# Spreading the per-batch value projection and the second batch's first statistics over the first attention loop

A Trainium2 kernel in raw Bass, reviewed for correctness before it was run.

## The reference

~~~python
import numpy as np
import jax
import jax.numpy as jnp
def _softmax(x, axis=-1):
    return jax.nn.softmax(x, axis=axis)
def _gelu(x):
    return jax.nn.gelu(x, approximate=True)
def _silu(x):
    return jax.nn.silu(x)
def _sigmoid(x):
    return jax.nn.sigmoid(x)
def _layernorm(x, axis=-1, eps=1e-05):
    m = jnp.mean(x, axis=axis, keepdims=True)
    v = jnp.var(x, axis=axis, keepdims=True)
    return (x - m) / jnp.sqrt(v + eps)
def _scatter_add(tgt, idx, src, axis=0):
    return tgt.at[idx].add(src)
def _segment_sum(src, seg, n):
    return jax.ops.segment_sum(src, seg, n)
kernel_name = 'mk_flamingo_gated_d1_seqx_r4_84fd6c'
def setup_inputs(seed: int=0):
    np.random.seed(seed)
    _w = jnp.asarray
    def _rec_inputs():
        import jax
        import jax.numpy as jnp
        _rk = jax.random.key(seed)
        x = -0.0003929 + 0.9999 * jax.random.normal(jax.random.fold_in(_rk, 1), (4, 1024, 256), jnp.float32)
        _lenS = 1024 - jax.random.randint(jax.random.fold_in(_rk, 7), (4,), 0, max(1, 1024 // 4) + 1, jnp.int32)
        _lenS2 = 77 - jax.random.randint(jax.random.fold_in(_rk, 8), (4,), 0, max(1, 77 // 4) + 1, jnp.int32)
        _ctx_768P = jax.random.normal(jax.random.fold_in(_rk, 11), (4, 16, 192), jnp.float32)
        _ctx_768c = jax.random.dirichlet(jax.random.fold_in(_rk, 511), 0.3 * jnp.ones((16,), jnp.float32), (4, 77))
        _ctx_768t = jnp.einsum('bsk,bkd->bsd', _ctx_768c, _ctx_768P)
        _ctx_768t = _ctx_768t * jax.lax.rsqrt(jnp.mean(jnp.square(_ctx_768t)) + 1e-12) * 0.953939
        ctx_768 = -7.36909e-05 + 0.999899 * (_ctx_768t + 0.3 * jax.random.normal(jax.random.fold_in(_rk, 611), (4, 77, 192), jnp.float32))
        _g = jax.random.normal(jax.random.fold_in(_rk, 9001), (2, 1), jnp.float32)
        _g = jnp.sign(_g) * jnp.maximum(jnp.abs(_g), 1.0) + (_g == 0) * 1.0
        g_xattn = _g[0]
        g_ffn = _g[1]
        return (x, ctx_768, g_xattn, g_ffn)
    x, ctx_768, g_xattn, g_ffn = _rec_inputs()
    def _L0_xattn_setup():
        import jax, jax.numpy as jnp
        import numpy as np
        EPS = 1e-05
        def layernorm(x, g, b):
            mu = jnp.mean(x, axis=-1, keepdims=True)
            var = jnp.mean(jnp.square(x - mu), axis=-1, keepdims=True)
            return (x - mu) * jax.lax.rsqrt(var + EPS) * g + b
        key = jax.random.key(seed)
        ks = jax.random.split(key, 12)
        B, L1, L2 = (8, 512, 512)
        D1, D2, E = (256, 192, 256)
        s1, s2, se = (D1 ** (-0.5), D2 ** (-0.5), E ** (-0.5))
        return {'modality1': jax.random.normal(ks[0], (B, L1, D1), jnp.float32), 'modality2': jax.random.normal(ks[1], (B, L2, D2), jnp.float32), 'ln1_g': jnp.ones((D1,), jnp.float32), 'ln1_b': jnp.zeros((D1,), jnp.float32), 'ln2_g': jnp.ones((D2,), jnp.float32), 'ln2_b': jnp.zeros((D2,), jnp.float32), 'Wq': jax.random.normal(ks[2], (D1, E), jnp.float32) * s1, 'bq': jax.random.normal(ks[3], (E,), jnp.float32) * 0.01, 'Wk': jax.random.normal(ks[4], (D2, E), jnp.float32) * s2, 'bk': jax.random.normal(ks[5], (E,), jnp.float32) * 0.01, 'Wv': jax.random.normal(ks[6], (D2, E), jnp.float32) * s2, 'bv': jax.random.normal(ks[7], (E,), jnp.float32) * 0.01, 'Wo': jax.random.normal(ks[8], (E, D1), jnp.float32) * se, 'bo': jax.random.normal(ks[9], (D1,), jnp.float32) * 0.01}
    _L0_xattn_all = _L0_xattn_setup()
    _L0_xattn_in = {k: v for k, v in _L0_xattn_all.items() if k in ('ln1_g', 'ln1_b', 'ln2_g', 'ln2_b', 'Wq', 'bq', 'Wk', 'bk', 'Wv', 'bv', 'Wo', 'bo')}
    del _L0_xattn_all
    def _L0_ffn_setup():
        import jax, jax.numpy as jnp
        import numpy as np
        B, S, D, H, E = (2, 512, 256, 1024, 8)
        TOP_K = 2
        key = jax.random.key(seed)
        ks = jax.random.split(key, 5)
        scale = 0.02
        return {'x': jax.random.normal(ks[0], (B, S, D), dtype=jnp.float32), 'gate_w': jax.random.normal(ks[1], (D, E), dtype=jnp.float32) * scale, 'gate_b': jnp.zeros((E,), dtype=jnp.float32), 'w1': jax.random.normal(ks[2], (E, D, H), dtype=jnp.float32) * scale, 'b1': jnp.zeros((E, H), dtype=jnp.float32), 'w2': jax.random.normal(ks[3], (E, H, D), dtype=jnp.float32) * scale, 'b2': jnp.zeros((E, D), dtype=jnp.float32)}
    _L0_ffn_all = _L0_ffn_setup()
    _L0_ffn_in = {k: v for k, v in _L0_ffn_all.items() if k in ('gate_w', 'gate_b', 'w1', 'b1', 'w2', 'b2')}
    del _L0_ffn_all
    return {'x': x, 'ctx_768': ctx_768, 'g_xattn': g_xattn, 'g_ffn': g_ffn, 'L0_xattn_ln1_g': _L0_xattn_in['ln1_g'], 'L0_xattn_ln1_b': _L0_xattn_in['ln1_b'], 'L0_xattn_ln2_g': _L0_xattn_in['ln2_g'], 'L0_xattn_ln2_b': _L0_xattn_in['ln2_b'], 'L0_xattn_Wq': _L0_xattn_in['Wq'], 'L0_xattn_bq': _L0_xattn_in['bq'], 'L0_xattn_Wk': _L0_xattn_in['Wk'], 'L0_xattn_bk': _L0_xattn_in['bk'], 'L0_xattn_Wv': _L0_xattn_in['Wv'], 'L0_xattn_bv': _L0_xattn_in['bv'], 'L0_xattn_Wo': _L0_xattn_in['Wo'], 'L0_xattn_bo': _L0_xattn_in['bo'], 'L0_ffn_gate_w': _L0_ffn_in['gate_w'], 'L0_ffn_gate_b': _L0_ffn_in['gate_b'], 'L0_ffn_w1': _L0_ffn_in['w1'], 'L0_ffn_b1': _L0_ffn_in['b1'], 'L0_ffn_w2': _L0_ffn_in['w2'], 'L0_ffn_b2': _L0_ffn_in['b2']}
def reference(x, ctx_768, g_xattn, g_ffn, L0_xattn_ln1_g, L0_xattn_ln1_b, L0_xattn_ln2_g, L0_xattn_ln2_b, L0_xattn_Wq, L0_xattn_bq, L0_xattn_Wk, L0_xattn_bk, L0_xattn_Wv, L0_xattn_bv, L0_xattn_Wo, L0_xattn_bo, L0_ffn_gate_w, L0_ffn_gate_b, L0_ffn_w1, L0_ffn_b1, L0_ffn_w2, L0_ffn_b2):
    import jax
    import jax.numpy as jnp
    def _L0_xattn_ref(modality1, modality2, ln1_g, ln1_b, ln2_g, ln2_b, Wq, bq, Wk, bk, Wv, bv, Wo, bo):
        import jax, jax.numpy as jnp
        import numpy as np
        EPS = 1e-05
        def layernorm(x, g, b):
            mu = jnp.mean(x, axis=-1, keepdims=True)
            var = jnp.mean(jnp.square(x - mu), axis=-1, keepdims=True)
            return (x - mu) * jax.lax.rsqrt(var + EPS) * g + b
        E = Wq.shape[1]
        scaling = E ** (-0.5)
        x1 = layernorm(modality1, ln1_g, ln1_b)
        x2 = layernorm(modality2, ln2_g, ln2_b)
        q = x1 @ Wq + bq
        k = x2 @ Wk + bk
        v = x2 @ Wv + bv
        scores = jnp.einsum('bqe,bke->bqk', q, k) * scaling
        attn = jax.nn.softmax(scores, axis=-1)
        ctx = jnp.einsum('bqk,bke->bqe', attn, v)
        return ctx @ Wo + bo
    def _L0_ffn_ref(x, gate_w, gate_b, w1, b1, w2, b2):
        import jax, jax.numpy as jnp
        import numpy as np
        B, S, D, H, E = (2, 512, 256, 1024, 8)
        TOP_K = 2
        gate_logits = jnp.einsum('bsd,de->bse', x, gate_w) + gate_b
        gate_weights = jax.nn.softmax(gate_logits, axis=-1)
        topk_values, topk_indices = jax.lax.top_k(gate_weights, TOP_K)
        hidden = jax.nn.relu(jnp.einsum('bsd,edh->bseh', x, w1) + b1)
        expert_out = jnp.einsum('bseh,ehd->bsed', hidden, w2) + b2
        sel = jnp.take_along_axis(expert_out, topk_indices[..., None], axis=2)
        return jnp.sum(topk_values[..., None] * sel, axis=2)
    x = x + jnp.tanh(g_xattn[0]) * _L0_xattn_ref(_layernorm(x, axis=-1), ctx_768, L0_xattn_ln1_g, L0_xattn_ln1_b, L0_xattn_ln2_g, L0_xattn_ln2_b, L0_xattn_Wq, L0_xattn_bq, L0_xattn_Wk, L0_xattn_bk, L0_xattn_Wv, L0_xattn_bv, L0_xattn_Wo, L0_xattn_bo)
    x = x + jnp.tanh(g_ffn[0]) * _L0_ffn_ref(_layernorm(x, axis=-1), L0_ffn_gate_w, L0_ffn_gate_b, L0_ffn_w1, L0_ffn_b1, L0_ffn_w2, L0_ffn_b2)
    return x
_drawn_inputs = setup_inputs
def setup_inputs(seed=0):
    import zlib
    import numpy as np
    out = dict(_drawn_inputs(seed))
    spreads = {'L0_xattn_ln1_g': (1.0, 0.2),
     'L0_xattn_ln1_b': (0.0, 0.489),
     'L0_xattn_ln2_g': (1.0, 0.2),
     'L0_xattn_ln2_b': (0.0, 0.1),
     'L0_ffn_gate_b': (0.0, 0.361),
     'L0_ffn_b1': (0.0, 0.789),
     'L0_ffn_b2': (0.0, 0.358)}
    factors = {'L0_xattn_bq': 34.138, 'L0_xattn_bk': 64.0, 'L0_xattn_bv': 8.0, 'L0_xattn_bo': 7.398}
    for name, (base, spread) in spreads.items():
        noise = np.random.default_rng([zlib.crc32(name.encode()), seed]).standard_normal(out[name].shape)
        drawn = base * np.exp(spread * noise) if base else spread * noise
        out[name] = jnp.asarray(drawn.astype(out[name].dtype))
    for name, factor in factors.items():
        out[name] = (out[name] * factor).astype(out[name].dtype)
    return out
~~~

## The kernel before

This version passed the check below.

Parts that the change does not touch are left out, as marked.

~~~python
import concourse.bass as bass
from concourse import mybir
from contextlib import ExitStack
def gated_attention_and_routed_experts(
    nc, x, ctx_768, g_xattn, g_ffn, ln1_g, ln1_b, ln2_g, ln2_b, Wq, bq, Wk, bk, Wv, bv, Wo, bo,
    gate_w, gate_b, w1, b1, w2, b2, out,
):
    F32, F16, I32, U32 = mybir.dt.float32, mybir.dt.float16, mybir.dt.int32, mybir.dt.uint32
    U8 = mybir.dt.uint8
    ALU = mybir.AluOpType
    ACT = mybir.ActivationFunctionType
    AX = mybir.AxisListType
    ds = bass.ds
    P = 128
    B, L, D = x.shape
    _, LC, DC = ctx_768.shape
    E, _, H = w1.shape
    KO = 2
    T = L // P
    NT = B * T
    ND = D // P
    NH = H // P
    NC = B * LC
    DC2 = DC - P
    N = B * L
    S = (KO * N + E * (P - 1)) // P
    FULL = [max(0, -(-(KO * L * (b + 1) - E * (P - 1)) // P)) for b in range(B)]
    GC, TC = D, D + E
    XW = D + E + 1
    EPS = 1e-5
    SCALE = float(Wq.shape[1]) ** -0.5
    EB = 2
    NB = 2
    AT = {2: 1, 3: 17}
    CNT = {1: 0, 2: 14, 3: 30}
    DX, LX = D + E, LC + E
    U = 4
    NHB = NH // 2
    NA = 4 * NH + 2 * NH
# ... lines 40 to 43 left out
    xs = nc.dram_tensor("xs", (E * N + P, XW), F32, kind="Internal").ap()
    with ExitStack() as ctx:
        def sb(name, shape, dt=F32):
            return ctx.enter_context(nc.sbuf_tensor(name, shape, dt))
        def sem(name):
            return ctx.enter_context(nc.semaphore(name))
        hid = ctx.enter_context(nc.psum_tensor("hid", [P, 2 * H], F32))
        bank = [hid[:, i * 512:(i + 1) * 512] for i in range(4)]
        bank += [ctx.enter_context(nc.psum_tensor(f"bank{i}", [P, 512], F32)) for i in range(4, 8)]
# ... lines 53 to 56 left out
        RAW = ND * H + NH * D
# ... lines 58 to 96 left out
        gates_in = sb("gates_in", [P, 2])
        tg = sb("tg", [P, 2])
        ln1c = sb("ln1c", [P, 2 * ND])
        ln1s = sb("ln1s", [P, ND])
# ... lines 101 to 114 left out
        KT = [scr(NC), scr(NC)]
# ... lines 116 to 122 left out
        VT = [sc2[:, 4 * D:4 * D + NC], sc2[:, 4 * D + NC:4 * D + 2 * NC]]
        sc3 = w1h[:, (E - EB) * ND * H:E * ND * H].bitcast(F32)
        Wq_s = sc3[:, 0:ND * D].rearrange("p (c d) -> p c d", c=ND)
        so = ND * D
        Wo_s = sc3[:, so:so + ND * DX].rearrange("p (c d) -> p c d", c=ND)
        so += ND * DX
        ln2r = sc3[:, so:so + 2 * DC].rearrange("p (c d) -> p c d", c=2)
        so += 2 * DC
        bor = sc3[:, so:so + DX]
        so += DX
        b1row = sc3[0:E * NH, so:so + P]
        assert so + P <= EB * ND * H // 2
# ... lines 135 to 146 left out
        KQ = [sb(f"KQ{c}", [P, B, LX]) for c in range(ND)]
        cst = sb("cst", [P, NC])
        VO = sb("VO", [P, B * DX])
        adr = VO[96:97, 0:E * NA].bitcast(I32).rearrange("p (e n) -> p e n", e=E)
        xb = [sb(f"xb{i}", [P, T, DX]) for i in range(2)]
        xext = sb("xext", [P, T, XW])
        pr = [sb(f"pr{i}", [P, LC]) for i in range(4)]
# ... lines 154 to 247 left out
        s_b1k = sem("s_b1k")
        s_tanh = sem("s_tanh")
        s_ln1 = sem("s_ln1")
        s_cst2 = sem("s_cst2")
# ... lines 252 to 263 left out
        s_vt = sem("s_vt")
        s_vtc = sem("s_vtc")
        s_u = sem("s_u")
        s_woT = sem("s_woT")
# ... lines 268 to 270 left out
        s_wog = sem("s_wog")
        s_wogc = sem("s_wogc")
        s_km = sem("s_km")
        s_kmc = sem("s_kmc")
# ... lines 275 to 277 left out
        s_cp = sem("s_cp")
        s_cc = sem("s_cc")
        s_vo = sem("s_vo")
        s_voc = sem("s_voc")
        s_vob = sem("s_vob")
        s_st = sem("s_st")
        s_mv = sem("s_mv")
# ... lines 285 to 334 left out
        s_lo1 = sem("s_lo1")
        s_gg = sem("s_gg")
        s_inve = sem("s_inve")
        s_b1e = sem("s_b1e")
        s_pow = sem("s_pow")
        s_pn = sem("s_pn")
        s_nmr = sem("s_nmr")
        s_diag = sem("s_diag")
        s_rest = sem("s_rest")
        s_restc = sem("s_restc")
        g_ix = sem("g_ix")
        g_T = sem("g_T")
        g_xT = sem("g_xT")
        g_mm1 = sem("g_mm1")
        g_tb = sem("g_tb")
        g_hb = sem("g_hb")
        g_hh = sem("g_hh")
        g_hl = sem("g_hl")
        g_mm2 = sem("g_mm2")
        g_y1 = sem("g_y1")
        g_q = sem("g_q")
        g_y2 = sem("g_y2")
        g_out = sem("g_out")
        s_raw = [sem(f"s_raw{k}") for k in range(6)]
        g_xg = [sem(f"g_xg{u}") for u in range(U)]
        def tile_tokens(ap, b):
            return ap[ds(b * L, L), :].rearrange("(p i) d -> p i d", p=P)
        x_rows = x.rearrange("b l d -> (b l) d")
        out_rows = out.rearrange("b l d -> (b l) d")
        w1_v = w1.rearrange("e (c p) h -> p (e c) h", p=P)
        w2_v = w2.rearrange("e (c p) d -> p (e c) d", p=P)
        def turned(b, i):
            return bank[i % 2 if b < NB else 7][:, 0:ND * P]
        def scored(b, i):
            return bank[2 + i % 2 if b < NB else 6][:, 0:LX]
        def prob_T(b, i):
            return bank[4 if b < NB else 6][0:LC, 0:P]
        def attended(b, i):
            return bank[5 + i % 2 if b < NB else 7][:, 0:DX]
        vo_bank = [0, 1, 4, 5]
        placed = bank[7][:, 0:T * E].rearrange("p (t e) -> p t e", t=T)
        counted = bank[7][:, 0:E]
        turned_row = bank[7][0:1, P:2 * P]
        ranked = bank[7][:, 2 * P:2 * P + 2 * E].rearrange("p (j e) -> p j e", j=2)
        turned_x = bank[5][:, 0:ND * P].bitcast(F16)
        summed = bank[4][:, 0:D]
        def hi_turn(e, j):
            if e < E - EB:
                return 2 * e + j + 1
            return 2 * (E - EB) + ((1, 3), (2, 4))[e - (E - EB)][j]
        def tile_at(j):
            return [j] if 0 <= j < T else []
        def attention_steps(s):
            return [(b, s - AT[b]) for b in range(NB, B) if 0 <= s - AT[b] <= 14]
        def round_of(s):
            for b in range(B):
                if s < FULL[b]:
                    return b
            return B
        def slots_of(r):
            return slice(FULL[r - 1] if r else 0, FULL[r] if r < B else S)
        block = ctx.enter_context(nc.Block())
        @block.sync
        def _(sp):
            def row(ap, n):
                return ap.rearrange("(a n) -> a n", a=1).to_broadcast([P, n])
            sp.dma_start(ctx_s[0:LC, :, :], ctx_768.rearrange("b l d -> l b d")).then_inc(s_ctx, 16)
            sp.dma_start(ln2r[:, 0, :], row(ln2_g, DC)).then_inc(s_ctx, 16)
            sp.dma_start(ln2r[:, 1, :], row(ln2_b, DC)).then_inc(s_ctx, 16)
            for j, g in enumerate((g_xattn, g_ffn)):
                sp.dma_start(gates_in[:, j:j + 1], row(g, 1)).then_inc(s_small, 16)
            sp.dma_start(bor[:, 0:D], row(bo, D)).then_inc(s_small, 16)
            sp.dma_start(gbr[:], row(gate_b, E)).then_inc(s_small, 16)
            with nc.allow_non_contiguous_dma(reason="columns of small vectors"):
                for dst, src in ((ln1c[:, 0:ND], ln1_g), (ln1c[:, ND:2 * ND], ln1_b), (bqc[:], bq),
                                 (bkc[:], bk), (bvc[:], bv), (boc[:], bo)):
                    sp.dma_start(dst, src.rearrange("(c p) -> p c", p=P)).then_inc(s_small, 16)
            sp.dma_start(b1row, b1.rearrange("e (c p) -> (e c) p", p=P)).then_inc(s_b1, 16)
            def load_x(b):
# ... lines 414 to 434 left out
            sp.dma_start(xs[E * N:E * N + P, :], xext[:, 0, :]).then_inc(s_zst, 16)
            sp.wait_ge(s_voc, B)
            sp.wait_ge(s_cc, 1)
            load_expert(4)
            load_expert(5)
# ... lines 440 to 477 left out
        def _(pool):
# ... lines 479 to 517 left out
            def scatter_rows(b, first, last):
                for n in range(first, last):
# ... lines 520 to 526 left out
                    g.indirect_dma_start(out=xs, out_offset=bass.IndirectOffsetOnAxis(ap=dest[:, n:n + 1], axis=0),
                                         in_=xext[:, i, :], in_offset=None).then_inc(s_scat, 16)
            def pad_rows():
                pool.wait_ge(s_scat, B * KO * T * 16)
# ... lines 531 to 534 left out
            def scatter_pads(n):
# ... lines 536 to 539 left out
                g.indirect_dma_start(out=xs, out_offset=bass.IndirectOffsetOnAxis(ap=pad_i[:, n:n + 1], axis=0),
                                     in_=xext[:, j, :], in_offset=None, bounds_check=E * N - 1,
                                     oob_is_err=False).then_inc(s_pads, 16)
            def root_1(b):
# ... lines 544 to 592 left out
            def scatter(s):
# ... lines 594 to 598 left out
                g.indirect_dma_start(out=out_rows,
                                     out_offset=bass.IndirectOffsetOnAxis(ap=idx[s % U][:, 0:1], axis=0),
                                     in_=y2[s % 3], in_offset=None, compute_op=ALU.add).then_inc(g_out, 16)
            index(0)
            index(1)
# ... lines 604 to 631 left out
        def _(act):
# ... lines 633 to 644 left out
            act.wait_ge(s_small, 16 * 10)
            a.activation(tg[:], gates_in[:], ACT.Tanh).then_inc(s_tanh, 1)
            a.mul(ln1s[:], ln1c[:, 0:ND], SCALE).then_inc(s_ln1, 1)
            act.wait_ge(s_ln1, 1)
# ... lines 649 to 681 left out
            for c in range(ND):
                act.wait_ge(s_vt, c + 1)
                a.activation(VT[c], bank[2 + c][:, 0:NC], ACT.Identity, bias=bvc[:, c:c + 1]).then_inc(s_vtc, 1)
            for c in range(ND):
                act.wait_ge(s_kq, c + 1)
# ... lines 687 to 690 left out
            act.wait_ge(s_cp, 1)
            a.mul(cst[:], bank[6][:, 0:NC], SCALE).then_inc(s_cc, 1)
            square(2, 0)
            def rows_copy(b, i):
# ... lines 695 to 844 left out
        def _(dve):
# ... lines 846 to 854 left out
            dve.wait_ge(s_const, 16)
            v.tensor_scalar(rs2[0:LC, :], mv2[0:LC, :, 1], EPS, None, ALU.add).then_inc(s_mv2, 1)
            dve.wait_ge(s_rs2, 1)
            for b in range(B):
# ... lines 859 to 871 left out
            def scales(p):
# ... lines 873 to 877 left out
                dve.wait_ge(s_bnd, 2 * p + 2)
                v.tensor_scalar(sclr[:], bnd[:], 1e-15, None, ALU.max).then_inc(s_bnd2, 1)
                dve.wait_ge(s_bnd2, p + 1)
                v.tensor_scalar(bnd2[:], sclr[:].bitcast(I32), 0x7F800000, None, ALU.bitwise_and).then_inc(s_msb, 1)
                dve.wait_ge(s_msb, p + 1)
                v.reciprocal(sclr[:], bnd2[:].bitcast(F32)).then_inc(s_sclr, 1)
                dve.wait_ge(s_sclr, p + 1)
                v.tensor_scalar(scl[:, e, 0], sclr[:, :, 0], 2.0 ** 14, None, ALU.mult)
                v.tensor_scalar(scl[:, e, 1], sclr[:, :, 1], 2.0 ** 13, None, ALU.mult).then_inc(s_scl, 1)
                dve.wait_ge(s_scl, p + 1)
                v.tensor_tensor(gg[:, e], scl[:, e, 0], scl[:, e, 1], ALU.mult).then_inc(s_gg, 1)
# ... lines 889 to 895 left out
                if (e, j) == (4, 0):
                    dve.wait_ge(s_rest, 4)
                n = ND * H
                ins = v.scalar_tensor_tensor(wl[:, ds(e * n, n)], src, scl[:, e, j:j + 1],
                                             wh[:, ds(e * n, n)], ALU.mult, ALU.subtract)
                if j == 1 or e == by_pe[0]:
                    ins.then_inc(s_lo, 1)
                elif e >= E - EB:
                    ins.then_inc(s_lo1, 1)
            def lo_parts(e):
                lo_part(e, 0)
                lo_part(e, 1)
            def stats_1(b, first, last):
                if first == 0:
                    dve.wait_ge(s_x[b % 2], (b // 2 + 1) * 16)
                for i in range(first, last):
                    v.bn_stats(st[b % 2][:, i, :], xb[b % 2][:, i, 0:D]).then_inc(s_st, 1)
            def mean_1(b):
                dve.wait_ge(s_st, (b + 1) * T)
                v.memset(tick[:], 0)
                for i in range(T):
                    v.bn_aggr(mv[b % 2][:, i, :], st[b % 2][:, i, :]).then_inc(s_mv, 1)
                dve.wait_ge(s_mv, (b + 1) * T)
                v.tensor_scalar(vv[b % 2][:], mv[b % 2][:, :, 1], 1.0 + EPS, EPS * EPS, ALU.mult, ALU.add).then_inc(s_vv, 1)
            stats_1(0, 0, T)
            mean_1(0)
            dve.wait_ge(s_small, 16 * 10)
            dve.wait_ge(s_u, 1)
            v.tensor_tensor(uq[:], bank[7][:, 0:ND], bqc[:], ALU.add).then_inc(s_uc, 1)
            v.scalar_tensor_tensor(gw_s[:], bank[7][:, 8:8 + E].rearrange("p (a e) -> p a e", a=1).to_broadcast([P, ND, E]),
                                   -1.0 / D, gw_s[:], ALU.mult, ALU.add).then_inc(s_gwc, 1)
            dve.wait_ge(s_gwc, 1)
            for c in range(ND):
                v.tensor_copy(KQ[c][:, :, LC:LX], gw_s[:, c:c + 1, :].to_broadcast([P, B, E])).then_inc(s_gkq, 1)
            dve.wait_ge(s_b1c, 1)
            v.tensor_copy(b1s[:], b1raw[:]).then_inc(s_b1k, 1)
            dve.wait_ge(s_wog, 1)
            v.tensor_copy(Wo_s[:, :, D:DX], bank[7][:, 32:32 + ND * E].rearrange("p (c e) -> p c e", c=ND)).then_inc(s_wogc, 1)
            v.tensor_copy(bor[:, D:DX], bank[7][:, 64:64 + E]).then_inc(s_wogc, 1)
            dve.wait_ge(s_km, 1)
            for c in range(ND):
                v.scalar_tensor_tensor(KQ[c][:, :, 0:LC], bank[7][:, 0:NC].rearrange("p (b n) -> p b n", b=B), -1.0 / D,
                                       KQ[c][:, :, 0:LC], ALU.mult, ALU.add).then_inc(s_kmc, 1)
            scales_start(0)
            dve.wait_ge(s_tanh, 1)
            dve.wait_ge(s_wogc, 2)
            for b in range(B):
                dve.wait_ge(s_vo, b + 1)
                v.tensor_tensor(VO[0:LC, b * DX:(b + 1) * DX], bank[vo_bank[b]][0:LC, 0:DX], bor[0:LC, :], ALU.add).then_inc(s_voc, 1)
            dve.wait_ge(s_voc, B)
            v.tensor_scalar(VO[0:LC, :], VO[0:LC, :], tg[0:LC, 0:1], None, ALU.mult).then_inc(s_vob, 1)
            scales(0)
            stats_1(1, 0, T)
            mean_1(1)
            seg_n = [0]
            def seg_step(ins):
                seg_n[0] += 1
                ins.then_inc(s_seg, 1)
            def seg_wait():
                dve.wait_ge(s_seg, seg_n[0])
            def segments_1(old, new):
                seg_step(v.tensor_tensor(seg_d[:], new[:], old[:], ALU.subtract))
                seg_wait()
                seg_step(v.tensor_tensor(seg_c[:], incl[:], seg_d[:].rearrange("p (a e) -> p a e", a=1).to_broadcast([P, E, E]),
                                         ALU.mult))
                seg_wait()
                seg_step(v.tensor_reduce(seg_e[:], seg_c[:], AX.X, ALU.add))
                seg_wait()
                seg_step(v.scalar_tensor_tensor(seg_b[:], seg_e[:], total[:, 0:1], seg_d[:], ALU.add, ALU.subtract))
                seg_wait()
                seg_step(v.tensor_tensor(seg_u[:], old[:], seg_b[:], ALU.subtract))
                seg_step(v.tensor_tensor(total[:], total[:], seg_e[:, E - 1:E], ALU.add))
            def segments_2():
                seg_wait()
                seg_step(v.scalar_tensor_tensor(seg_r[:, 1:E + 1], seg_u[:], float(P), rows_e[:], ALU.mult, ALU.add))
                seg_wait()
                seg_step(v.tensor_tensor(seg_s[:], seg_r[:, 1:E + 1], seg_r[:, 0:E], ALU.subtract))
                seg_wait()
                seg_step(v.scalar_tensor_tensor(seg_t[:], seg_b[:], slot[:, 0:1], seg_s[:], ALU.is_le, ALU.mult))
                seg_step(v.tensor_copy(seg_r[:, 0:1], seg_r[:, E:E + 1]))
                seg_wait()
                seg_step(v.tensor_reduce(seg_x[:], seg_t[:], AX.X, ALU.add))
                seg_wait()
                seg_step(v.tensor_tensor(slot_off[:], slot_off[:], seg_x[:], ALU.add))
                seg_wait()
            def counts_1(r):
                dve.wait_ge(s_cnt, r + 1)
                seg_step(v.tensor_copy(nti[:], counted))
                seg_step(v.tensor_copy(cnt[:], counted))
                seg_wait()
                seg_step(v.tensor_scalar(ntj[:], nti[:], P.bit_length() - 1, None, ALU.arith_shift_right))
                seg_wait()
                seg_step(v.tensor_copy(seg_f[r % 2][:], ntj[:]))
# ... lines 989 to 995 left out
            def partials_1():
                r = B
                dve.wait_ge(s_rowT, r)
                seg_step(v.tensor_scalar(nti[:], nti[:], P - 1, None, ALU.add))
                seg_wait()
                seg_step(v.tensor_scalar(ntj[:], nti[:], P.bit_length() - 1, None, ALU.arith_shift_right))
                seg_wait()
                seg_step(v.tensor_copy(seg_f[r % 2][:], ntj[:]))
                seg_wait()
                segments_1(seg_f[(r + 1) % 2], seg_f[r % 2])
            def partials_2():
# ... lines 1007 to 1014 left out
                seg_wait()
                v.tensor_scalar(slot_row[:], slot_row[:], float(E * N), None, ALU.min).then_inc(s_row, 1)
            def tables(r):
                at = slots_of(r)
                dve.wait_ge(s_rowT, r + 1)
                v.tensor_copy(row_tab[:, at], turned_row[:, at]).then_inc(s_tab, 1)
                dve.wait_ge(s_tab, 3 * r + 1)
                v.tensor_scalar(exp_tab[:, at], row_tab[:, at], N.bit_length() - 1, None,
                                ALU.arith_shift_right).then_inc(s_rtab, 1)
                dve.wait_ge(s_rtab, 2 * r + 1)
                v.tensor_scalar(exp_tab[:, at], exp_tab[:, at], E - 1, None, ALU.min).then_inc(s_rtab, 1)
                dve.wait_ge(s_rtab, 2 * r + 2)
                v.tensor_scalar(at_tab[:, at], exp_tab[:, at], NA, None, ALU.mult).then_inc(s_tab, 2)
            def pads():
                full, ceil = seg_f[(B - 1) % 2], seg_f[B % 2]
# ... lines 1030 to 1035 left out
                def per_e(ap):
                    return ap[:].rearrange("p (a e) -> p a e", a=1).to_broadcast([P, 2, E])
                step(v.tensor_scalar(pad_full[:], full[:], float(P), None, ALU.mult))
                step(v.tensor_scalar(pad_ceil[:], ceil[:], float(P), None, ALU.mult))
                done()
                step(v.tensor_tensor(pad_c[:], pos_last[:], per_e(pad_full), ALU.is_ge))
# ... lines 1042 to 1047 left out
            def pads_place():
# ... lines 1049 to 1063 left out
                step(v.tensor_tensor(pad_o[:], pad_o[:], pad_c[:], ALU.mult))
                step(v.tensor_scalar(pad_a[:], pad_a[:], -float(2 * E * N), None, ALU.add))
                done()
                step(v.tensor_tensor(pad_a[:], pad_a[:], pad_o[:], ALU.mult))
                done()
                v.tensor_scalar(pad_i[:].rearrange("p (j e) -> p j e", j=2), pad_a[:], float(2 * E * N), None,
                                ALU.add).then_inc(s_padi, 1)
            def score_in(b, i):
                dve.wait_ge(s_sc, b * T + i + 1)
                if i == 0:
                    dve.wait_ge(s_rs, b + 1)
                    dve.wait_ge(s_cc, 1)
                if b * T + i >= 4:
                    dve.wait_ge(s_p2, b * T + i - 3)
                o = scored(b, i)
                v.scalar_tensor_tensor(pr[i % 4][:], o[:, 0:LC], rs[b % 2][:, i:i + 1], cst[:, ds(b * LC, LC)], ALU.mult, ALU.add)
                v.tensor_copy(xb[b % 2][:, i, D:DX], o[:, LC:LX]).then_inc(s_si, 1)
                dve.wait_ge(s_si, b * T + i + 1)
                v.tensor_reduce(nms[:, i:i + 1], pr[i % 4][:], AX.X, ALU.max, negate=True).then_inc(s_nm, 1)
# ... lines 1083 to 1099 left out
            def mean_2(b):
# ... lines 1101 to 1104 left out
                dve.wait_ge(s_mv3, (b + 1) * T)
                v.tensor_scalar(vv[b % 2][:], mv[b % 2][:, :, 1], EPS, None, ALU.add).then_inc(s_vv3, 1)
            def rows_norm_2(b, first, last):
                dve.wait_ge(s_rs3, b + 1)
# ... lines 1109 to 1117 left out
            def choose_1(b):
                dve.wait_ge(s_rs3, b + 1)
                v.tensor_tensor(lgd[:], xb[b % 2][:, :, D:DX], rs[b % 2][:].rearrange("p (t a) -> p t a", a=1).to_broadcast([P, T, E]),
                                ALU.mult).then_inc(s_lga, 1)
                dve.wait_ge(s_lga, b + 1)
# ... lines 1123 to 1145 left out
            def gates(b):
# ... lines 1147 to 1151 left out
                dve.wait_ge(s_gr, b + 1)
                v.tensor_scalar(gr[:], gr[:], tg[:, 1:2], None, ALU.mult).then_inc(s_gtg, 1)
                dve.wait_ge(s_gtg, b + 1)
                dve.wait_ge(s_ge, b + 1)
                if b:
                    dve.wait_ge(s_scat, b * KO * T * 16)
                else:
                    dve.wait_ge(s_zst, 16)
                v.tensor_tensor(xext[:, :, GC:TC], ge[:], gr[:].rearrange("p (t a) -> p t a", a=1).to_broadcast([P, T, E]),
                                ALU.mult).then_inc(s_gx, 1)
            def places(b):
                dve.wait_ge(s_pos, b + 1)
                for k in range(KO):
                    v.tensor_tensor(ohp[:, k * T:(k + 1) * T, :], oh[:, k, :, :], placed, ALU.mult).then_inc(s_ohp, 1)
                if b == B - 1:
                    v.tensor_copy(pos_last[:], placed[:, T - 2:T, :]).then_inc(s_posl, 1)
                dve.wait_ge(s_ohp, 2 * (b + 1))
                v.tensor_reduce(lp[:], ohp[:], AX.X, ALU.add).then_inc(s_lp, 1)
                v.tensor_reduce(msum[:], msk[:].rearrange("p t e -> p e t"), AX.X, ALU.add).then_inc(s_msum, 1)
                dve.wait_ge(s_lp, b + 1)
                if b:
                    dve.wait_ge(s_scat, b * KO * T * 16)
                v.scalar_tensor_tensor(dest[:], ixf[:].rearrange("p k t -> p (k t)"), float(N), lp[:], ALU.mult,
                                       ALU.add).then_inc(s_dest, 1)
                dve.wait_ge(s_msum, b + 1)
                v.tensor_tensor(macc[:], macc[:], msum[:], ALU.add).then_inc(s_macc, 1)
            def tile_of(b, k):
                for i in tile_at(k - 4):
                    row_sums(b, i, i + 1)
                    residual(b, i)
                for i in tile_at(k - 5):
                    stats_2(b, i, i + 1)
                for i in tile_at(k - 1):
                    score_in(b, i)
            for k in range(T + 5):
                tile_of(0, k)
                if k in (1, 2):
                    lo_part(0, k - 1)
                if k in (3, 5):
                    lo_part(1, k // 2 - 1)
                if k == 9:
                    scales_start(1)
                if k == 10:
                    scales(1)
            mean_2(0)
            lo_part(2, 0)
            choose_1(0)
            choose_2(0)
            gates(0)
            places(0)
            rows_norm_2(0, T // 2, T)
            lo_part(3, 0)
            lo_part(3, 1)
            for k in range(T + 5):
                tile_of(1, k)
                if k == 1:
                    scales_start(2)
                    low_rows(0, 0, T)
                    scales(2)
                if k in (2, 3):
                    lo_part(4, k - 2)
                if k == 4:
                    counts_1(0)
                if k in (5, 6):
                    lo_part(5, k - 5)
                if k == 6:
                    counts_2()
                if k == 8:
                    tables(0)
                if k == 9:
                    scales_start(3)
                if k == 10:
                    scales(3)
            mean_2(1)
            lo_part(6, 0)
            dve.wait_ge(s_rs3, 2)
            v.scalar_tensor_tensor(nmr[:], mv[1][:, :, 0], -1.0, rs[1][:], ALU.mult, ALU.mult).then_inc(s_nmr, 1)
            choose_1(1)
            choose_2(1)
            rows_norm_2(1, T // 2, T)
# ... lines 1232 to 1254 left out
            def attention_end(s):
                for b, j in attention_steps(s):
                    if j in (0, 1):
                        stats_1(b, j * T // 2, (j + 1) * T // 2)
                    if j == 1:
                        mean_1(b)
                    if j == 11:
                        choose_1(b)
# ... lines 1263 to 1332 left out
        def _(pe):
# ... lines 1334 to 1372 left out
                mm = t.matmul(bank[7][:, 8:8 + E], ones[:], gw_s[:, c, :], start=c == 0, stop=c == ND - 1)
            mm.then_inc(s_u, 1)
            pe.wait_ge(s_wqTc, ND)
            pe.wait_ge(s_ktc, ND)
            for c in range(ND):
                for ec in range(ND):
                    mm = t.matmul(bank[4 + c][:, 0:NC], WqT[:, ec, c * P:(c + 1) * P], KT[ec], start=ec == 0,
                                  stop=ec == ND - 1)
                mm.then_inc(s_kq, 1)
            def norms(p):
                pe.wait_ge(s_ssq, 2 * p + 2)
                if p:
                    pe.wait_ge(s_nrmc, p)
                else:
                    pe.wait_ge(s_vtc, ND)
                t.matmul(bank[7 if p else 3][:, 0:6], ones[:], ssq[:, 2 * p:2 * p + 2, :].rearrange("p e k -> p (e k)"),
                         start=True, stop=True).then_inc(s_nrm, 1)
            pe.wait_ge(s_gwc, 1)
            pe.wait_ge(s_uc, 1)
            for kc in range(ND):
                for c in range(ND):
                    t.matmul(bank[7][:, 32 + kc * E:32 + (kc + 1) * E], WoT[:, c, kc * P:(kc + 1) * P], gw_s[:, c, :],
                             start=c == 0, stop=c == ND - 1)
            for c in range(ND):
                mm = t.matmul(bank[7][:, 64:64 + E], boc[:, c:c + 1].to_broadcast([P, P]), gw_s[:, c, :],
                              start=c == 0, stop=c == ND - 1)
            mm.then_inc(s_wog, 1)
            pe.wait_ge(s_uc, 1)
            pe.wait_ge(s_b1c, 1)
            for ec in range(ND):
                mm = t.matmul(bank[6][:, 0:NC], uq[:, ec:ec + 1].to_broadcast([P, P]), KT[ec], start=ec == 0, stop=ec == ND - 1)
            mm.then_inc(s_cp, 1)
            pe.wait_ge(s_wogc, 2)
            pe.wait_ge(s_kqc, ND)
            for c in range(ND):
                mm = t.matmul(bank[7][:, 0:NC].rearrange("p (b n) -> p b n", b=B), ones[:], KQ[c][:, :, 0:LC],
                              start=c == 0, stop=c == ND - 1)
            mm.then_inc(s_km, 1)
            norms(0)
            pe.wait_ge(s_vtc, ND)
            for b in range(B):
                for ec in range(ND):
                    mm = t.matmul(bank[vo_bank[b]][0:LC, 0:DX], VT[ec][:, b * LC:(b + 1) * LC], Wo_s[:, ec, :],
                                  start=ec == 0, stop=ec == ND - 1)
                mm.then_inc(s_vo, 1)
            pe.wait_ge(s_cc, 1)
            pe.wait_ge(s_voc, B)
            pe.wait_ge(s_kmc, ND)
            pe.wait_ge(s_nrmc, 1)
            def count(r):
                pe.wait_ge(s_macc, r + 1)
                pe.wait_ge(s_nrmc, 4 if r else 3)
                if r:
                    pe.wait_ge(s_tab, 3 * r)
                t.matmul(counted, ones16[:], macc[:], start=True, stop=True).then_inc(s_cnt, 1)
            def turn_table(r):
                pe.wait_ge(s_row, r + 1)
                t.matmul(turned_row, slot_row[:, 0:1], ident[:], start=True, stop=True).then_inc(s_rowT, 1)
            def rank_pads():
                pe.wait_ge(s_padc, 1)
                o = ranked
                t.matmul(o, before16[:], pad_c16[:], start=True, stop=False)
                t.matmul(o[:, 1:2, :], ones16[:], pad_c16[:, 0:1, :], start=False, stop=True).then_inc(s_rank, 1)
            def turn(b, i):
                pe.wait_ge(s_x[b % 2], (b // 2 + 1) * 16)
                if b < NB:
                    if b * T + i >= 2:
                        pe.wait_ge(s_xT, b * T + i - 1)
                    if (b, i) == (1, 0):
                        pe.wait_ge(s_restc, 4)
                elif i == 0:
                    pe.wait_ge(s_nrmc, 4)
                    pe.wait_ge(s_ohp, 2 * b)
                    pe.wait_ge(s_tab, 3 * b - 2)
                else:
                    pe.wait_ge(s_x1, b * T + i - 1)
                for c in range(ND):
                    mm = t.transpose(turned(b, i)[:, c * P:(c + 1) * P], xb[b % 2][:, i, c * P:(c + 1) * P], ident[:])
                mm.then_inc(s_t1, 1)
            def scores(b, i):
                pe.wait_ge(s_xT, b * T + i + 1)
                if b < NB:
                    if b * T + i >= 2:
                        pe.wait_ge(s_si, b * T + i - 1)
                elif b * T + i > NB * T:
                    pe.wait_ge(s_prT, b * T + i)
                else:
                    pe.wait_ge(s_x1, b * T)
                o = scored(b, i)
                for c in range(ND):
                    mm = t.matmul(o, xT[i % 2][:, c, :], KQ[c][:, b, :], start=c == 0, stop=c == ND - 1)
                mm.then_inc(s_sc, 1)
            def turn_prob(b, i):
                pe.wait_ge(s_pr, b * T + i + 1)
                if b < NB and b * T + i:
                    pe.wait_ge(s_prT, b * T + i)
                t.transpose(prob_T(b, i), pr[i % 4][:], ident[:]).then_inc(s_p2, 1)
            def attend(b, i):
                pe.wait_ge(s_prT, b * T + i + 1)
                if b < NB:
                    if b * T + i >= 2:
                        pe.wait_ge(s_x1, b * T + i - 1)
                    else:
                        pe.wait_ge(s_vob, 1)
                else:
                    pe.wait_ge(s_xT, b * T + min(i + 2, T))
                t.matmul(attended(b, i), prT[i % 2][0:LC, :], VO[0:LC, ds(b * DX, DX)], start=True,
                         stop=True).then_inc(s_o, 1)
            def lo_raw(b):
                e = by_pe[b]
                pe.wait_ge(s_xT, (b + 1) * T)
                pe.wait_ge(s_si, (b + 1) * T)
                pe.wait_ge(s_diag, 2 * b + 2)
                for j in range(4):
                    t.matmul(bank[j], diag, raw_2[raw_of[e]][:, j * 512:(j + 1) * 512], start=True, stop=False)
            def lo_rest(b):
                e = by_pe[b]
                pe.wait_ge(s_hi1, hi_turn(e, 1))
                for j in range(4):
                    t.matmul(bank[j], minus16, w2h[:, ds(e * NH * D + j * 512, 512)], start=False,
                             stop=True).then_inc(s_rest, 1)
            def position(b):
                pe.wait_ge(s_m16, b + 1)
                pe.wait_ge(s_x1, (b + 1) * T)
                pe.wait_ge(s_nrmc, (2, 4, 4, 4)[b])
                if b:
                    pe.wait_ge(s_macc, b)
                    pe.wait_ge(s_tab, 3 * b - 2)
                t.matmul(placed, before16[:], msk16[:], start=True, stop=False)
                for j in range(1, T):
                    t.matmul(placed[:, j:T, :], ones16[:], msk16[:, 0:T - j, :], start=False, stop=False)
                t.matmul(placed, ones16[:], macc[:].rearrange("p (a e) -> p a e", a=1).to_broadcast([P, T, E]),
                         start=False, stop=True).then_inc(s_pos, 1)
            def tile_of(b, k):
                for i in tile_at(k):
                    turn(b, i)
                for i in tile_at(k - 1):
                    scores(b, i)
                for i in tile_at(k - 2):
                    turn_prob(b, i)
                for i in tile_at(k - 3):
                    attend(b, i)
            for k in range(T + 3):
                tile_of(0, k)
                if k == 8:
                    norms(1)
            lo_raw(0)
            lo_rest(0)
            position(0)
            for k in range(T + 3):
                tile_of(1, k)
                if k == 0:
                    pe.wait_ge(s_ohp, 2)
                    norms(2)
                if k == 2:
                    count(0)
                if k == 6:
                    turn_table(0)
                if k == 8:
                    pe.wait_ge(s_tab, 1)
                    norms(3)
            lo_raw(1)
            lo_rest(1)
            def attention_mid(s):
                for b, j in attention_steps(s):
                    for i in tile_at(j - 3):
                        turn_prob(b, i)
                    for i in tile_at(j - 2):
                        turn(b, i)
            def attention_end(s):
                for b, j in attention_steps(s):
                    for i in tile_at(j - 2):
                        scores(b, i)
                    for i in tile_at(j - 3):
                        attend(b, i)
                    if j == 12:
                        position(b)
                for r in range(1, B):
                    if s == CNT[r]:
                        count(r)
                    if s == CNT[r] + 2:
                        turn_table(r)
                if s == CNT[3] + 5:
                    turn_table(B)
                if s == CNT[3] + 7:
# ... lines 1558 to 1654 left out
_INS = ['x', 'ctx_768', 'g_xattn', 'g_ffn', 'L0_xattn_ln1_g', 'L0_xattn_ln1_b', 'L0_xattn_ln2_g', 'L0_xattn_ln2_b',
        'L0_xattn_Wq', 'L0_xattn_bq', 'L0_xattn_Wk', 'L0_xattn_bk', 'L0_xattn_Wv', 'L0_xattn_bv', 'L0_xattn_Wo',
        'L0_xattn_bo', 'L0_ffn_gate_w', 'L0_ffn_gate_b', 'L0_ffn_w1', 'L0_ffn_b1', 'L0_ffn_w2', 'L0_ffn_b2']
_OUTS = [((4, 1024, 256), 'float32')]
def kernel(**inputs):
# ... lines 1660 to 1665 left out
    for name in _INS:
        a = _np.ascontiguousarray(inputs[name])
        arrays[f"in_{name}_dram"] = a
        args.append(nc.dram_tensor(f"in_{name}_dram", a.shape, _mybir.dt.from_np(a.dtype), kind="ExternalInput").ap())
    for i, (shape, dtype) in enumerate(_OUTS):
        dt = _mybir.dt.from_np(_np.dtype(dtype))
        args.append(nc.dram_tensor(f"out_{i}_dram", shape, dt, kind="ExternalOutput").ap())
# ... lines 1673 to 1677 left out
~~~

## The change

The four value-projection matmuls and their evacuations used to run as one block before attention began, which kept PE and DVE busy ahead of the first tile. The new version does only batch 0 up front and places batches 1 to 3, with the batch 1 layernorm statistics, in the steps of the first loop. The tanh gate is folded into the bias row once, so each evacuation is a single fused multiply-add and the pass over all of `VO` disappears. The projections move to PSUM banks 5, 6 and 7, so banks 0, 1 and 4 are free for the loop from the start.

~~~diff
--- before.py
+++ after.py
@@ -370,9 +370,9 @@
         def prob_T(b, i):
             return bank[4 if b < NB else 6][0:LC, 0:P]
         def attended(b, i):
             return bank[5 + i % 2 if b < NB else 7][:, 0:DX]
-        vo_bank = [0, 1, 4, 5]
+        vo_bank = [5, 6, 7, 7]
         placed = bank[7][:, 0:T * E].rearrange("p (t e) -> p t e", t=T)
         counted = bank[7][:, 0:E]
         turned_row = bank[7][0:1, P:2 * P]
         ranked = bank[7][:, 2 * P:2 * P + 2 * E].rearrange("p (j e) -> p j e", j=2)
@@ -931,23 +931,23 @@
             v.tensor_copy(b1s[:], b1raw[:]).then_inc(s_b1k, 1)
             dve.wait_ge(s_wog, 1)
             v.tensor_copy(Wo_s[:, :, D:DX], bank[7][:, 32:32 + ND * E].rearrange("p (c e) -> p c e", c=ND)).then_inc(s_wogc, 1)
             v.tensor_copy(bor[:, D:DX], bank[7][:, 64:64 + E]).then_inc(s_wogc, 1)
+            dve.wait_ge(s_tanh, 1)
+            dve.wait_ge(s_wogc, 2)
+            v.tensor_scalar(bor[0:LC, :], bor[0:LC, :], tg[0:LC, 0:1], None, ALU.mult).then_inc(s_vob, 1)
             dve.wait_ge(s_km, 1)
             for c in range(ND):
                 v.scalar_tensor_tensor(KQ[c][:, :, 0:LC], bank[7][:, 0:NC].rearrange("p (b n) -> p b n", b=B), -1.0 / D,
                                        KQ[c][:, :, 0:LC], ALU.mult, ALU.add).then_inc(s_kmc, 1)
             scales_start(0)
-            dve.wait_ge(s_tanh, 1)
-            dve.wait_ge(s_wogc, 2)
-            for b in range(B):
+            def values(b):
+                dve.wait_ge(s_vob, 1)
                 dve.wait_ge(s_vo, b + 1)
-                v.tensor_tensor(VO[0:LC, b * DX:(b + 1) * DX], bank[vo_bank[b]][0:LC, 0:DX], bor[0:LC, :], ALU.add).then_inc(s_voc, 1)
-            dve.wait_ge(s_voc, B)
-            v.tensor_scalar(VO[0:LC, :], VO[0:LC, :], tg[0:LC, 0:1], None, ALU.mult).then_inc(s_vob, 1)
+                v.scalar_tensor_tensor(VO[0:LC, b * DX:(b + 1) * DX], bank[vo_bank[b]][0:LC, 0:DX], tg[0:LC, 0:1], bor[0:LC, :],
+                                       ALU.mult, ALU.add).then_inc(s_voc, 1)
+            values(0)
             scales(0)
-            stats_1(1, 0, T)
-            mean_1(1)
             seg_n = [0]
             def seg_step(ins):
                 seg_n[0] += 1
                 ins.then_inc(s_seg, 1)
@@ -1188,8 +1188,14 @@
                 if k in (1, 2):
                     lo_part(0, k - 1)
                 if k in (3, 5):
                     lo_part(1, k // 2 - 1)
+                if k in (3, 4, 6):
+                    values(k // 2)
+                if k in (7, 8):
+                    stats_1(1, (k - 7) * T // 2, (k - 6) * T // 2)
+                if k == 8:
+                    mean_1(1)
                 if k == 9:
                     scales_start(1)
                 if k == 10:
                     scales(1)
@@ -1408,16 +1414,20 @@
                 mm = t.matmul(bank[7][:, 0:NC].rearrange("p (b n) -> p b n", b=B), ones[:], KQ[c][:, :, 0:LC],
                               start=c == 0, stop=c == ND - 1)
             mm.then_inc(s_km, 1)
             norms(0)
-            pe.wait_ge(s_vtc, ND)
-            for b in range(B):
+            def values(b):
+                if b == 0:
+                    pe.wait_ge(s_vtc, ND)
+                if b == 1:
+                    pe.wait_ge(s_cc, 1)
+                if b == B - 1:
+                    pe.wait_ge(s_voc, b)
                 for ec in range(ND):
                     mm = t.matmul(bank[vo_bank[b]][0:LC, 0:DX], VT[ec][:, b * LC:(b + 1) * LC], Wo_s[:, ec, :],
                                   start=ec == 0, stop=ec == ND - 1)
                 mm.then_inc(s_vo, 1)
-            pe.wait_ge(s_cc, 1)
-            pe.wait_ge(s_voc, B)
+            values(0)
             pe.wait_ge(s_kmc, ND)
             pe.wait_ge(s_nrmc, 1)
             def count(r):
                 pe.wait_ge(s_macc, r + 1)
@@ -1472,9 +1482,9 @@
                 if b < NB:
                     if b * T + i >= 2:
                         pe.wait_ge(s_x1, b * T + i - 1)
                     else:
-                        pe.wait_ge(s_vob, 1)
+                        pe.wait_ge(s_voc, i + 1)
                 else:
                     pe.wait_ge(s_xT, b * T + min(i + 2, T))
                 t.matmul(attended(b, i), prT[i % 2][0:LC, :], VO[0:LC, ds(b * DX, DX)], start=True,
                          stop=True).then_inc(s_o, 1)
@@ -1513,9 +1523,12 @@
                 for i in tile_at(k - 3):
                     attend(b, i)
             for k in range(T + 3):
                 tile_of(0, k)
+                if k in (2, 3, 5):
+                    values((k + 1) // 2)
                 if k == 8:
+                    pe.wait_ge(s_voc, B)
                     norms(1)
             lo_raw(0)
             lo_rest(0)
             position(0)
~~~

## The check

The check is the build for the chip, then a run in the instruction-level simulator with its race detector on. The run must end, and the outputs must be finite and agree with the reference within bounds. The ways it can end:

A. it passes
B. a data race: two accesses to the same memory (SBUF, PSUM or DRAM) that nothing orders, a PSUM bank conflict among them
C. a semaphore race: a wait that different increments can meet, or an increment or clear that is not ordered with a wait and can change what the wait sees
D. deadlock or hang: instructions wait on each other for ever, whether the build finds the cycle, the simulator stops, or the run times out
E. NaN or inf turns up in an output or on the way
F. wrong values: finite, but they differ from the reference by more than the check allows
G. a read of memory that was never written or still holds another tile's data, or an access out of bounds
H. the build refuses the kernel: no space, an operand or instruction that the hardware rules do not allow, or a check of the builder such as low-precision accumulation
I. the chip stops the program with an error

## The review, before the run

**PSUM banks, `vo_bank = [5, 6, 7, 7]`.**
- Bank 5, batch 0. It last held the `s_kq` product for c=1. PE passed `pe.wait_ge(s_kqc, ND)` before the `s_km` matmul. The next writer is `attend(0,0)`, which now waits `s_voc >= 1`, so DVE has read the bank.
- Bank 6, batch 1. It held the `s_cp` product, read by ACT into `cst`. `values(1)` waits `s_cc`. The next writer is `attend(0,1)`, which waits `s_voc >= 2`.
- Bank 7, batch 2. Earlier readers are the `uq`, `gw_s`, `Wo_s`, `bor` and `KQ` instructions on DVE. PE has waited `s_uc`, `s_gwc`, `s_wogc` and `s_kmc`. `norms(0)` uses bank 3, and no tile function with b < NB touches bank 7.
- Bank 7, batch 3. `pe.wait_ge(s_voc, b)` with b=3 means batch 2 has been evacuated. `norms(1)` is the next user and waits `s_voc >= B`.
- Banks 0, 1 and 4 lose a user. The old projections wrote them after waits that PE still passes before `turn(0,0)`.

**Counts.** PE calls `values` at k=2,3,5 with `(k+1)//2` = 1,2,3. DVE calls it at k=3,4,6 with `k//2` = 1,2,3. With `values(0)` ahead of the loop, `s_vo` and `s_voc` both end at 4. Each has one incrementing engine, in order. The branch `wait_ge(s_voc, i + 1)` is reached only for b=0 and i=0,1.

**VO.** `attend(0,*)` reads only columns 0:264, while later evacuations write disjoint columns. Batch 1 is covered by the `s_voc >= 2` wait, and batches 2 and 3 by the wait at k=8. `adr` sits on partition 96, outside `0:LC` = 0:77.

**Deadlock.**
- PE k=3 needs `values(0)`, which DVE does before the loop.
- PE k=4 `attend(0,1)` needs DVE k=3. That needs `scores(0,2)` from PE k=3 and `lo_part(1,0)`.
- PE k=5 `values(3)` needs DVE k=4. That needs `scores(0,3)`, `attend(0,0)` and `values(2)`, all issued by PE k=4.
- PE k=8 needs DVE k=6, whose PE inputs are issued by k=6.

The new edges all point backward. `attend(0,1)` now also depends on ACT's high part for expert 1. That closes a cycle only if ACT waits for `attend(0,1)` or later PE work first, and the DVE placement at k=3 suggests it does not.

**Scratch lifetime.** `Wo_s` and `bor` lie in the `w1h` space of the last experts, and `VT` lies in `sc2`. SP still waits `s_voc >= B` and `s_cc` before `load_expert(4)`. After the fourth `s_voc`, nothing reads `VT`, `Wo_s` or `bor`. This release now comes at DVE k=6. It would hang only if ACT squared expert 4 before the tile work that DVE needs by k=6. `norms(1)`, which needs only experts 2 and 3, sits at k=8, so the squares of expert 4 should come later.

**Gate folding.** The old value was (p + bor)·tg; the new one is p·tg + bor·tg. The in-place scale of `bor` follows waits on `s_small`, `s_tanh` and `s_wogc >= 2`. Each evacuation waits `s_vob`, so the same-engine read-after-write is covered. The operand order matches the `scalar_tensor_tensor` in `score_in`. There is one PSUM tensor input, within the limit that the Trainium skill's "PSUM — Partial Sum Buffer" page sets for a Vector instruction. All operands start at partition 0. Only rounding changes, with a remote chance of a near-tie in top-2 routing.

**Statistics of batch 1.** k=7 covers rows 0:4 and k=8 covers 4:8, so `s_st` reaches 16 before `mean_1(1)` waits for it. They use `st[1]`, `mv[1]` and `vv[1]`, apart from batch 0's buffers. `rs[1]` is first needed by `score_in(1,0)`, which waits `s_rs >= 2`. Pool's `root_1(1)` starts later. That matters only if Pool owes loop 0 something after it, and no visible line shows such a debt.

**KQ.** `scores` reads columns 0:85. `s_kmc` follows the `s_gkq` copies in DVE order, so dropping the early `s_voc` wait loses no ordering.

**Least trusted place:** the in-order ACT, Pool and SP streams against the later `s_voc` and `s_vv` increments, because parts of them are not shown.

Chances: A 86%, B 4%, C 1%, D 5%, E 0.5%, F 2%, G 0.5%, H 0.5%, I 0.5%.

Forecast: A

## The result

The version passed the check. It also gave the right result on a Trainium2 chip.

## An earlier try

An earlier version of this change read memory that it had not written, or went out of bounds:

~~~text
RuntimeError: Attempt to read data for sbuf tensor VO (id: 54) accessed memory that's uninitialized
~~~

From that version to this one:

~~~diff
--- before.py
+++ after.py
@@ -1184,19 +1184,19 @@
                 for i in tile_at(k - 1):
                     score_in(b, i)
             for k in range(T + 5):
                 tile_of(0, k)
                 if k in (1, 2):
                     lo_part(0, k - 1)
                 if k in (3, 5):
                     lo_part(1, k // 2 - 1)
                 if k in (3, 4, 6):
-                    values((k + 1) // 2 if k < 6 else 3)
+                    values(k // 2)
                 if k in (7, 8):
                     stats_1(1, (k - 7) * T // 2, (k - 6) * T // 2)
                 if k == 8:
                     mean_1(1)
                 if k == 9:
                     scales_start(1)
                 if k == 10:
                     scales(1)
             mean_2(0)
~~~

## Which parts matter

Each of these was run through the same check:

- the change without its part at lines 935 to 935 (from `dve.wait_ge(s_km, 1)`) of the kernel before: deadlocked ("DeadlockException: Deadlock detected! / simulate(): machine quiescent with 32 timeline(s) still parked — deadlock: /   core 0 I-13557: parked on DeviceAcquire { device: Engine { engine: PE, component: WAIT_STAGE }, role: OTHER, parts: DeviceParts { mask: 65535, mode: 0 } }")
- the change without its part at lines 940 to 1192 (from `dve.wait_ge(s_tanh, 1)`) of the kernel before: failed with a data race ("RaceCondition: Single-core race (core 0) / READ(w1h) without proper synchronization with prior op WRITE(w1h) which is DVE instruction #41, but this READ is only synchronized with DVE instructions through #40. / Prior Instruction I-9020 : DVE TensorScalarPtr wait:S[s_wogc]>=2 out=[dt.float32@w1h_set+7568:[[8192, 77], [1, 264]]] in=[dt.float32@w1h_set+7568:[[8192, 77], [1, 264]], dt.float32@tg_set:[[2, 77], [1, 1]]] op0=AluOpType.mult reverse0=False op1=AluOpType.bypass reverse1=False apply_transpose=False is_tensor_scalar_addr=False is_scalar_tensor_tenso")

## Why

The riskiest point is that `s_voc` and `s_vo` carry only counts, while `values(b)` names a batch. PE issues batches at k=2, 3 and 5 with `values((k + 1) // 2)`, which gives 1, 2, 3. DVE evacuates at k=3, 4 and 6 with `values(k // 2)`, which also gives 1, 2, 3. With `values(0)` ahead of the loop on each engine, the nth increment belongs to the same batch on both sides.

The earlier try shows how small a slip breaks this. Its DVE line was `values((k + 1) // 2 if k < 6 else 3)`, which gives 2, 2, 3. Batch 2 was evacuated twice and batch 1 never. Every count still reached its target: `s_voc` ended at 4, and no wait could tell the difference. The 264 columns of `VO` for batch 1, 264:528, were never written, and the simulator stopped on a read of uninitialised `VO`. Counting the code, the first reader of those columns is `attend(1, 0)`. The tool text does not name the columns or the reader.

The second point is the gate folded into `bor`. The in-place `v.tensor_scalar(bor[0:LC, :], ...)` signals `s_vob`, and `values` opens with `dve.wait_ge(s_vob, 1)`. Two runs bear on it.

- With the scaling block left out, the run deadlocked. In DVE's code order that block stands before the `s_km` wait, and `values(0)` comes after it. No other visible line increments `s_vob`, so DVE waits there for an increment that never comes, and PE later lacks DVE's results. The message names a parked PE instruction, and which PE wait that is cannot be read from it.
- With the old evacuation kept after the new scaling, the race detector reported a read of `w1h` unsynchronised with a DVE TensorScalarPtr. That instruction covers 77 partitions and 264 columns in place and waits `s_wogc` >= 2, which matches the `bor` scaling. The read matches the old `v.tensor_tensor(VO[...], ..., bor[0:LC, :], ALU.add)`, which has no `s_vob` wait. The Trainium skill's "VectorE: DVE Perf Modes" page says the same: the engine's drain does not make a read-after-write on one engine safe. By reading, that variant would also stall, because DVE would wait for `s_vo` >= 2 before any tile, while PE issues `values(1)` only after `turn_prob(0, 0)`. That stall is not run.

PSUM reuse rests on these lines, beside waits that PE already had, such as `s_kqc` and `s_kmc`:

- Bank 5: `pe.wait_ge(s_voc, i + 1)` with i=0 makes `attend(0, 0)` wait for the batch 0 evacuation.
- Bank 6: `values(1)` on PE waits `s_cc`, after ACT has read the `cst` product. `attend(0, 1)` waits `s_voc` >= 2. By the visible lines, a constant 1 there would leave its write unordered with DVE's read of bank 6 (not run).
- Bank 7: batch 3 waits `pe.wait_ge(s_voc, b)` with b=3, so batch 2 has been read. `norms(1)` waits `s_voc` >= B.

That last wait does a second job. `attend(1, 0)` takes the `s_x1` branch and has no `s_voc` wait of its own. PE's program order after the k=8 wait orders it behind the writes to `VO`; it also needs the scores of tile (1, 0), which DVE takes in after those writes.

The loop does not stall because each new wait looks back. PE k=5 needs DVE k=4, whose `values(2)` needs PE k=3. DVE k=6 needs PE k=5. PE k=8 needs DVE k=6.

The algebra is unchanged: (p + bor)·tg became p·tg + bor·tg.

No run isolates the bank choices, the `s_voc` waits on PE, or the moved statistics. The hidden ACT, Pool and SP lines are vouched for only by the pass. Whether the change saves time is not shown.

## On a chip

The version gave the right result on a Trainium2 chip, so that run is settled; a single good run does not by itself show that every ordering holds under other timing. The Trainium skill's "PSUM — Partial Sum Buffer" page says two engines on one bank and quadrant at the same time raise an error and can corrupt data; the code's waits on banks 5, 6 and 7 are what argue against that here.

## The review in hindsight

The forecast was right. The deciding step was to write out both index sequences side by side: "PE calls `values` at k=2,3,5 with `(k+1)//2` = 1,2,3. DVE calls it at k=3,4,6 with `k//2` = 1,2,3." That is exactly the place where the earlier try failed. A check of the counts alone would have passed that try, since its `s_vo` and `s_voc` also came out at 4.

The step "Each evacuation waits `s_vob`, so the same-engine read-after-write is covered" is confirmed by the race that appeared when the evacuation was left without that wait. The backward-edge trace for deadlock and the bank-by-bank list agree with the pass, though no run tests them one by one.

The place named as least trusted, the in-order streams partly left out, held. That doubt was fair from the lines shown.

## What to carry to other kernels

When a block is spread over loop trips on two engines, tabulate the index each side computes on every trip, not only the number of increments: a semaphore count does not know which slice was written. The earlier try met every count and still left one batch of `VO` unwritten. When an operand is rescaled in place ahead of time, every later reader must be ordered behind that rescale by a wait, even on the same engine (where an explicit drain also serves), and when the rescale and the wait are on one engine the increment must come before the wait in that engine's order.
